# A change to a kernel

A Trainium2 kernel in raw Bass. Each change is traced through the code before it is run; then its result is given, and at the end why.

## The inputs

From the reference program:

~~~python
kernel_name = 'mk_xattn_ffn_d2_seqx_r4_fa2ed1'
~~~

The reference program's inputs, by name, type and shape:

~~~text
x: float32 [4, 1024, 256]
ctx_768: float32 [4, 77, 192]
mask_BxS2_bk0: bool [4, 77]
mask_BxS2_bf1: bool [4, 77]
L0_xattn_ln_x_g: float32 [192]
L0_xattn_ln_x_b: float32 [192]
L0_xattn_ln_l_g: float32 [256]
L0_xattn_ln_l_b: float32 [256]
L0_xattn_qn_g: float32 [64]
L0_xattn_kn_g: float32 [64]
L0_xattn_Wq: float32 [256, 256]
L0_xattn_Wkv: float32 [512, 192]
L0_xattn_Wlkv: float32 [512, 256]
L0_xattn_Wo: float32 [256, 256]
L0_xattn_bo: float32 [256]
L0_ffn_router_w: float32 [8, 256]
L0_ffn_w1: float32 [8, 1024, 256]
L0_ffn_b1: float32 [8, 1024]
L0_ffn_w2: float32 [8, 256, 1024]
L0_ffn_b2: float32 [8, 256]
L1_xattn_Wq: float32 [256, 256]
L1_xattn_Wk: float32 [192, 256]
L1_xattn_Wv: float32 [192, 256]
L1_xattn_Wo: float32 [256, 256]
L1_ffn_gate_w: float32 [256, 8]
L1_ffn_w1: float32 [8, 256, 512]
L1_ffn_w2: float32 [8, 256, 512]
L1_ffn_w3: float32 [8, 512, 256]
~~~

## The kernel

This version passes the check below. Parts that the changes do not touch are left out, as marked.

~~~python
from contextlib import ExitStack
import concourse.bass as bass
from concourse import mybir
F32 = mybir.dt.float32
F16 = mybir.dt.float16
I32 = mybir.dt.int32
U32 = mybir.dt.uint32
U8 = mybir.dt.uint8
ALU = mybir.AluOpType
ACT = mybir.ActivationFunctionType
AX = mybir.AxisListType
P = 128
B = 4
S = 1024
T = B * S // P
TB = S // P
D = 256
# ... lines 18 to 27 left out
E = 8
# ... lines 29 to 35 left out
    def sb(self, name, shape, dt=F32):
        return self.stack.enter_context(self.nc.sbuf_tensor(name, shape, dt))
    def ps(self, name, shape, dt=F32):
        return self.stack.enter_context(self.nc.psum_tensor(name, shape, dt))
    def sem(self, name):
        handle = self.nc.alloc_semaphore(name=name)
        self.own.append(handle)
        return handle
# ... lines 44 to 49 left out
def setup(nc, mem, g):
    g.x = mem.sb("x_sb", [P, T, D])
    g.ident = mem.sb("ident", [P, P])
    g.ident16 = mem.sb("ident16", [P, P], F16)
    g.ones = mem.sb("ones", [P, P])
    g.neghalf = mem.sb("neghalf", [P, 64])
    g.stats = mem.sb("stats", [P, T, 6])
    g.mean = mem.sb("mean", [P, T])
    g.rstd = mem.sb("rstd", [P, T])
    g.gain = mem.sb("gain", [P, HD0])
# ... lines 60 to 66 stand in the diff
    g.consts = mem.sem("consts")
    g.stat_steps, g.stat_roots = mem.sem("stat_steps"), mem.sem("stat_roots")
# ... lines 69 to 74 stand in the diff
    with ExitStack() as st:
        m = Mem(nc, st)
# ... lines 77 to 108 left out
        v_step, p_step = m.sem("c_v_step"), m.sem("c_p_step")
# ... lines 110 to 118 left out
        def _(sp):
            sp.dma_start(ctx[:], a["ctx"].rearrange("b m d -> m b d")).then_inc(ld_ctx, 16)
            sp.wait_ge(ld_w, 32)
            for i in range(B):
                sp.dma_start(g.x[:, i * TB:(i + 1) * TB, :],
                             a["x"][i * S:(i + 1) * S, :].rearrange("(t p) d -> p t d", p=P)).then_inc(g.x_in[i], 16)
# ... lines 125 to 133 left out
        def _(act):
# ... lines 135 to 153 left out
            act.activation(lnT[:, 0], tr[:, 2, 0:B * M].rearrange("p (b m) -> p b m", b=B), ACT.Identity,
                           bias=bx[:, 0:1], scale=gx[:, 0:1]).then_inc(ev, 1)
# ... lines 156 to 178 left out
        def _(pool):
# ... lines 180 to 185 left out
            for t in (g.ident, g.ident16):
                pool.affine_select(out=t[:], in_=t[:], compare_op=ALU.not_equal, fill=1.0, base=0,
                                   pattern=[[-1, P]], channel_multiplier=1).then_inc(g.consts, 1)
            pool.wait_ge(g.consts, 4)
            pool.memset(g.v1[:], 0.0).then_inc(made, 1)
            pool.affine_select(out=own2[:], in_=g.ones[:, 0:8], compare_op=ALU.is_ge, fill=0.0, base=0,
                               pattern=[[-HD1, 8]], channel_multiplier=1).then_inc(made, 1)
            pool.wait_ge(made, 2)
            pool.affine_select(out=own[:], in_=own2[:], compare_op=ALU.is_ge, fill=0.0, base=HD1 - 1,
                               pattern=[[HD1, 8]], channel_multiplier=-1).then_inc(made, 1)
# ... lines 196 to 203 left out
        def _(dve):
# ... lines 205 to 271 left out
        def _(pe):
# ... lines 273 to 280 left out
            def turn(src, k0):
                for b in range(B):
                    pe.transpose(tr[:, k0, b * M:(b + 1) * M], src[:, b, 0:P], g.ident[0:M, 0:M])
                    last = pe.transpose(tr[0:DC - P, k0 + 1, b * M:(b + 1) * M], src[:, b, P:DC],
                                        g.ident[0:M, 0:M])
                last.then_inc(t_done, 1)
# ... lines 287 to 335 left out
def attention0(nc, g, a):
# ... lines 337 to 341 left out
    EACH = TB * B // E
    KEYS = S + MP
    pieces_head = {3: 0, 6: 1}
    BESIDE = (1, 2, 4, 7, 8, 11, 12, 14, 15)
# ... lines 346 to 348 left out
    with ExitStack() as st:
# ... lines 350 to 378 left out
        py = hi[:, 1, :].rearrange("p (c d) -> p c d", c=2)
# ... lines 380 to 399 left out
        acc_done, den_done, r_done, inv_done = m.sem("a_acc"), m.sem("a_den"), m.sem("a_r"), m.sem("a_inv")
# ... lines 401 to 403 left out
        w_ld, w_kept = ([m.sem(f"a_{n}{i}") for i in range(2)] for n in ("w_ld", "w_kept"))
# ... lines 405 to 432 left out
        def outputs_before(b, j):
            return UNITS * b - 2 + sum(at < j for at in OUT_AT)
        @block.sync
# ... lines 436 to 442 stand in the diff
                sp.dma_start(home, made[:]).then_inc(second_kept, 16)
            for i, gate in enumerate((a["routerT"], a["gate"])):
                sp.dma_start(g.gw[:, i], gate.rearrange("(k p) e -> p k e", p=P)).then_inc(g.cleared, 16)
            def fetch(j):
                src, first = g.pieces[0][j % EACH]
# ... lines 448 to 450 left out
            def keep(j):
                first = g.pieces[0][j % EACH][1]
                sp.wait_ge(w_lo, j + 1)
                sp.dma_start(g.parts[0][:, :, j // EACH, first:first + PIECE], split[:, j % 2]).then_inc(w_kept[j % 2], 16)
# ... lines 455 to 462 left out
            for j in range(TB * B):
# ... lines 464 to 466 left out
                b, at = divmod(j - 2, len(BESIDE))
# ... lines 468 to 474 left out
            for i in range(2):
                sp.wait_ge(w_kept[i], 16 * (TB * B // 2 + 1))
        @block.tensor
        def _(pe):
# ... lines 479 to 615 left out
        def _(act):
            def gain_and_shift(t):
# ... lines 618 to 620 left out
                for k in range(2):
                    last = act.activation(lnT[:, t % 2, k, :], zT_of(t)[:, k, :], ACT.Identity, bias=bl[:, k:k + 1],
                                          scale=gl[:, k:k + 1])
# ... lines 624 to 639 left out
            def parts_out(t):
                act.wait_ge(t3_done, t + 1)
                at = t % TB * P
# ... lines 643 to 648 left out
            def exponentials(n):
# ... lines 650 to 659 left out
                bias = g.shift[:, B:B + 1] if k < TB else cshift[:, b:b + 1]
# ... lines 661 to 714 left out
        def _(pool):
# ... lines 716 to 729 left out
        def _(dve):
# ... lines 731 to 761 left out
            def sum_up(n):
# ... lines 763 to 766 left out
                if k == 1:
                    if U >= 2:
                        dve.wait_ge(den_done, U - 1)
                    dve.tensor_tensor(acc[:, U % 2], pr[:, (n - 1) % 4], pr[:, n % 4], ALU.add).then_inc(acc_done, 1)
                else:
                    dve.wait_ge(acc_done, TB * U + k - 1)
                    r = rows(k)
                    dve.tensor_tensor(acc[0:r, U % 2], acc[0:r, U % 2], pr[0:r, n % 4], ALU.add).then_inc(acc_done, 1)
            def normalise(u):
                dve.wait_ge(inv_done, u + 1)
                dve.wait_ge(ou_done, u + 1)
                dve.tensor_tensor(oT[:, u % 2, :], raw_o[:, u % 2, :], rden[:, u % 2, :], ALU.mult).then_inc(o_done, 1)
            def output_low(u):
                dve.wait_ge(o_hi, u + 1)
                dve.tensor_tensor(o16[:, 1, u % 2], oT[:, u % 2], o16[:, 0, u % 2], ALU.subtract).then_inc(o_lo, 1)
            def residual(x):
# ... lines 783 to 787 left out
                dve.scalar_tensor_tensor(xt, y_bank(x), 1.0 / WS, xt, ALU.mult, ALU.add).then_inc(x_done, 1)
# ... lines 789 to 791 left out
            def weight_low(q):
                dve.wait_ge(w_hi, q + 1)
                dve.scalar_tensor_tensor(split[:, q % 2, 1, :], raw[:, q % 2, :], WS, split[:, q % 2, 0, :],
                                         ALU.mult, ALU.subtract).then_inc(w_lo, 1)
# ... lines 796 to 842 left out
C = 2
BLOCKS = (2 * B * S + E * (P - 1)) // P
PAIRS = (2 * B * S // P - E) // C
# ... lines 846 to 851 stand in the diff
LAST = (B - 1) * TB
def bring_home(eng, g, layer, e):
    if e > 0:
        eng.wait_ge(g.w_home[layer], 32 * e)
    first = 0
    for home in g.homes:
        n = home.shape[3]
        eng.dma_start(home[:, :, e, :], g.parts[layer][:, :, e, first:first + n]).then_inc(g.w_home[layer], 16)
        first += n
def route(nc, g, layer):
    R = 4
    COLS = 2 * T
    WAYS = 8
    SETS = COLS // WAYS
    with ExitStack() as st:
        m = Mem(nc, st)
# ... lines 868 to 895 stand in the diff
        prk = m.ps(nm("prk"), [P, 512])
# ... lines 897 to 937 stand in the diff
                pe.wait_ge(z_done, t + 1)
                if t >= 2:
                    pe.wait_ge(ev, t - 1)
                for k in range(2):
                    last = pe.transpose(pz[t % 2][:, k, :], z[:, t % R, k * P:(k + 1) * P], g.ident[:])
                last.then_inc(t_done, 1)
            def logits(t):
                b, r = divmod(t, TB)
                pe.wait_ge(ev, t + 1)
                if b >= 2 and r == 0:
                    pe.wait_ge(chosen, b - 1)
# ... lines 949 to 952 left out
            turn(0)
            for t in range(1, T):
# ... lines 955 to 972 stand in the diff
            def copy_out(t):
                act.wait_ge(t_done, t + 1)
                if t >= 2:
                    act.wait_ge(lg_done, t - 1)
                act.copy(zTs[:, t % 2], pz[t % 2][:, 0:2, :]).then_inc(ev, 1)
            def token_high(t):
                if t % TB == 0:
                    act.wait_ge(g.x_home, 16 * (B * layer + t // TB + 1))
                act.copy(parts[:, t, 0:D], z[:, t % R, :]).then_inc(hi_done, 1)
            def exponentials(b):
                ts = slice(b * TB, (b + 1) * TB)
                act.wait_ge(shifted, b + 1)
                act.activation(ex[:, ts, :], l2[:, ts, :], ACT.Exp).then_inc(ex_done, 1)
                act.activation(e1[:, ts], sm[:, ts], ACT.Exp).then_inc(ex_done, 1)
            for t in range(T):
                copy_out(t)
                token_high(t)
# ... lines 990 to 1013 stand in the diff
                if t >= R:
                    dve.wait_ge(t_done, t - R + 1)
                dve.tensor_scalar(z[:, t % R, :], g.x[:, t, :], g.mean[:, t:t + 1], g.rstd[:, t:t + 1],
                                  ALU.subtract, ALU.mult).then_inc(z_done, 1)
# ... lines 1018 to 1022 left out
            def step(ins):
                n[0] += 1
                ins.then_inc(v_step, 1)
                dve.wait_ge(v_step, n[0])
            def choose(b):
                ts = slice(b * TB, (b + 1) * TB)
                dve.wait_ge(lg_done, (b + 1) * TB)
                step(dve.tensor_copy(lg[:, ts, :].rearrange("p t e -> p (t e)"), plg[b % 2][:, 0:TB * E]))
                for src, top, oh in ((lg, m0, oh0), (l2, m1, oh1)):
                    step(dve.tensor_reduce(top[:, ts], src[:, ts, :], AX.X, ALU.max))
                    step(dve.tensor_tensor(wk[:, ts, :], src[:, ts, :], over_e(top[:, ts], TB), ALU.is_equal))
                    step(dve.tensor_tensor(wk2[:, ts, :], wk[:, ts, :], over_t(rev[:], TB), ALU.mult))
                    step(dve.tensor_reduce(r0[:, ts], wk2[:, ts, :], AX.X, ALU.max))
                    step(dve.tensor_tensor(oh[:, ts, :], over_t(rev[:], TB), over_e(r0[:, ts], TB), ALU.is_equal))
# ... lines 1037 to 1048 stand in the diff
                ts = slice(b * TB, (b + 1) * TB)
                dve.wait_ge(ex_done, 2 * b + 2)
                step(dve.tensor_reduce(den[:, ts], ex[:, ts, :], AX.X, ALU.add))
# ... lines 1052 to 1058 stand in the diff
            for t in range(T):
                token_low(t)
# ... lines 1061 to 1063 left out
                        dve.wait_ge(g.stat_roots, 3 + 2 * layer)
                    center(t + R)
# ... lines 1066 to 1077 stand in the diff
            step(dve.tensor_scalar(pairsi[:], blocksi[:], 1, None, ALU.logical_shift_right))
            step(dve.tensor_scalar(oddi[:], blocksi[:], 1, None, ALU.bitwise_and))
# ... lines 1080 to 1082 left out
            step(dve.tensor_tensor_scan(cum_odd[:], g.ones[:, 0:E], odd[:], 0.0, ALU.mult, ALU.add))
            step(dve.tensor_scalar(limit[:], pairs[:], float(C * P), None, ALU.mult))
            step(dve.scalar_tensor_tensor(base[:], cum_pairs[:], float(C * P), limit[:], ALU.mult, ALU.subtract))
# ... lines 1086 to 1092 stand in the diff
            step(dve.tensor_tensor(lg[:], lg[:], wk2, ALU.add))
            for k, oh in enumerate((oh0, oh1)):
                step(dve.tensor_tensor(wk2, oh[:], lg[:], ALU.mult))
# ... lines 1096 to 1132 stand in the diff
            step(dve.tensor_reduce(odd_col[:], after[:], AX.X, ALU.add))
            step(dve.tensor_scalar(odd_col[:], odd_col[:], float(E - 1), None, ALU.min))
            step(dve.tensor_tensor(tiles[:], tiles[:], over_t(pair_end[:], NT), ALU.is_ge))
            step(dve.tensor_reduce(ecol[:], tiles[:], AX.X, ALU.add))
# ... lines 1137 to 1145 stand in the diff
    KINDS = 3
    PIECES = KINDS * E
# ... lines 1148 to 1151 left out
    cols = [1 if one else C for one in single]
    per = [4 if one else 2 for one in single]
    alone = [sum(single[:i]) for i in range(NT)]
    column = [C * PAIRS + alone[i] if single[i] else C * (i - alone[i]) for i in range(NT)]
    blocks = [sum(cols[:i]) for i in range(NT + 1)]
    landed = [16 * sum(cols[i % 2:i + 1:2]) for i in range(NT)]
# ... lines 1158 to 1165 left out
    def out_free(i, c):
        return next((blocks[j] + d + 1 for j in reversed(range(i)) for d in range(cols[j]) if out_of(j, d) == out_of(i, c)), 0)
# ... lines 1168 to 1174 stand in the diff
        hh = m.sb(nm("hh"), [P, 2, NF, C * P], F16)
        hl = m.sb(nm("hl"), [P, 2, NF, C * P], F16)
        ysb = m.sb(nm("ysb"), [P, 2, C, D])
        if layer == 0:
            b1 = m.sb(nm("b1"), [P, E, NF])
            b2 = m.sb(nm("b2"), [P, E, D])
# ... lines 1181 to 1187 stand in the diff
        flat = g.x[:].rearrange("p t d -> p (t d)")
        own_w = flat[:, 4 * PIECE:8 * PIECE].bitcast(F16).rearrange("p (s o n) -> p s o n", s=2, o=2)
        own_ld = [m.sem(nm(f"own_w{i}")) for i in range(2)]
        if layer == 0:
            raw = flat[:, 0:2 * PIECE].rearrange("p (s n) -> p s n", s=2)
            split = flat[:, 2 * PIECE:4 * PIECE].bitcast(F16).rearrange("p (s o n) -> p s o n", s=2, o=2)
            w_ld, w_kept = ([m.sem(f"x_{n}{i}") for i in range(2)] for n in ("w_ld", "w_kept"))
# ... lines 1195 to 1201 left out
        def expert_of(eng, i):
            n = PAIRS + alone[i] if single[i] else i - alone[i]
            return eng.value_load(g.expert[0:1, n:n + 1], min_val=0, max_val=E - 1)
# ... lines 1205 to 1213 left out
        def _(sp):
            def fetch_own(i):
                k = alone[i]
                if k >= 2:
                    sp.wait_ge(up_done, 2 * blocks[i - 3])
# ... lines 1219 to 1225 left out
            if layer == 0:
                sp.dma_start(b1[:], a["b1"]).then_inc(w_kept[0], 16)
            sp.wait_ge(t_done, 2)
            if layer == 0:
                sp.dma_start(b2[:], a["b2"].partition_broadcast(P)).then_inc(w_kept[1], 16)
# ... lines 1231 to 1235 left out
            for i in range(NT):
                j = i - FIRST_PIECE
                if layer == 0 and 0 <= j < PIECES:
                    first = g.pieces[1][j % KINDS][1]
                    sp.wait_ge(w_lo, j + 1)
                    sp.dma_start(g.parts[1][:, :, j // KINDS, first:first + PIECE], split[:, j % 2]
                                 ).then_inc(w_kept[j % 2], 16)
# ... lines 1243 to 1246 left out
            if layer == 0:
                for i in range(2):
                    sp.wait_ge(w_kept[i], 16 * (PIECES // 2 + 1))
            sp.wait_ge(g.w_home[layer], 32 * E)
        @block.gpsimd
        def _(pool):
# ... lines 1253 to 1258 stand in the diff
            def add_rows(i):
                s = i % 2
                if i > 0:
                    pool.wait_ge(sto[1 - s], landed[i - 1])
                for c in range(cols[i]):
                    pool.wait_ge(yev, blocks[i] + c + 1)
# ... lines 1265 to 1271 stand in the diff
                    gather(i + 3)
                add_rows(i)
            for i in (NT - 2, NT - 1):
                pool.wait_ge(sto[i % 2], landed[i])
        @block.tensor
        def _(pe):
            def turn(i):
                s = i % 2
                pe.wait_ge(ld[s], landed[i])
                if i >= 2:
                    pe.wait_ge(zev, i - 1)
                for c in range(cols[i]):
                    for k in range(4):
                        last = pe.transpose(pz[s][:, k, c * P:(c + 1) * P], zt[:, s, c, k * P:(k + 1) * P], g.ident16[:])
                last.then_inc(t_done, 1)
            def weights_up(i, e, wp, k, f):
                if not single[i]:
                    return up_w(wp, e, k, f)
                first = g.up_at(k, f)
                return own_w[:, alone[i] % 2, wp, first:first + P]
            def up(i, e):
# ... lines 1293 to 1296 left out
                    pe.wait_ge(g.w_home[layer], e * 32 + 32)
                elif i == WATCHED:
# ... lines 1299 to 1304 stand in the diff
                    for f in range(per[i]):
                        n = 0
# ... lines 1307 to 1312 left out
            def down(i, c, e):
                if c == 0:
                    pe.wait_ge(hi_done, len(units(i)) // cols[i] * blocks[i + 1])
                    pe.wait_ge(lo_done, len(units(i)) // cols[i] * blocks[i + 1])
# ... lines 1317 to 1322 left out
                                         start=(n == 0), stop=(n == 3 * NF - 1))
                        n += 1
# ... lines 1325 to 1331 stand in the diff
                    up(i + 1, e[i + 1])
                if i + 2 < NT:
# ... lines 1334 to 1340 left out
            if layer == 0:
                pe.wait_ge(yev, BLOCKS)
# ... lines 1343 to 1346 left out
        def _(act):
            def weight_high(j):
                act.wait_ge(w_ld[j % 2], 16 * (j // 2 + 1))
                act.wait_ge(w_kept[j % 2], 16 * (j // 2 + 1))
                act.mul(split[:, j % 2, 0, :], raw[:, j % 2, :], WS).then_inc(w_hi, 1)
            def activate(i, q, e):
# ... lines 1353 to 1355 left out
                act.wait_ge(up_done, 2 * blocks[i] + q + 1)
# ... lines 1357 to 1370 left out
            if layer == 0:
                act.wait_ge(w_kept[0], 16)
# ... lines 1373 to 1382 left out
        def _(dve):
            def weight_low(j):
# ... lines 1385 to 1395 stand in the diff
                    dve.wait_ge(lo_done, n - DEEP + 1)
                dve.wait_ge(act_done, n + 1)
                dve.wait_ge(up_done, 2 * blocks[i] + cols[i] + q + 1)
                dve.scalar_tensor_tensor(hidden(gt, n), ph[:, bank_of(i, cols[i] + q)], 1.0 / WS, hidden(h32, n),
                                         ALU.mult, ALU.mult).then_inc(g_done, 1)
            def low(i, q):
# ... lines 1402 to 1404 left out
                dve.wait_ge(hi_done, n + 1)
                own = (slice(None), i % 2, slice(per[i] * q, per[i] * q + per[i]), slice(0, cols[i] * P))
# ... lines 1407 to 1425 stand in the diff
                    else:
                        dve.tensor_scalar(ysb[:, i % 2, c, :], y[:, 0, :], share, 1.0 / WS,
# ... lines 1428 to 1446 left out
            dve.wait_ge(yev, BLOCKS)
def attention1(nc, g, a, at):
# ... lines 1449 to 1451 left out
    C = 4
    SUMMARY = TB + LAG + 3
    with ExitStack() as st:
# ... lines 1455 to 1475 left out
        s_done, add_done, max_done, sub_done, e_done = (m.sem("b_" + n) for n in ("s", "add", "max", "sub", "e"))
# ... lines 1477 to 1481 left out
        ld = [m.sem(f"b_ld{i}") for i in range(2)]
# ... lines 1483 to 1495 left out
        def _(sp):
            src = g.rows[0][0:B * S, :].rearrange("(t p) d -> p t d", p=P)
            for r in range(2):
                sp.dma_start(g.x[:, r:r + 1, :], src[:, r:r + 1, :]).then_inc(ld[r], 16)
# ... lines 1500 to 1511 left out
        def _(pe):
# ... lines 1513 to 1582 left out
        def _(act):
# ... lines 1584 to 1626 left out
        def _(pool):
# ... lines 1628 to 1645 left out
        def _(dve):
# ... lines 1647 to 1661 left out
            def tile_stats(base, b0, c):
                t = base + c
                dve.wait_ge(ld[c % 2], 16 * (TB // 2) * b0 + 16 * (c // 2) + 16)
                dve.wait_ge(g.consts, 4)
                dve.bn_stats(stats[:, c % R, :], g.x[:, bass.ds(t, 1), :]).then_inc(seen, 1)
            def body(base, b0, c, live):
# ... lines 1668 to 1670 left out
                if live(c - 1):
# ... lines 1672 to 1677 left out
                    dve.tensor_tensor(s[:, i].rearrange("p (n j) m -> p n j m", n=C),
                                      psc[:, :, 0:4 * M].rearrange("p n (j m) -> p n j m", m=M),
                                      at.bias[:, bass.ds(b0 + (c - 1) // TB, 1), :].rearrange("p (n o) m -> p n o m", n=1)
                                      .to_broadcast([P, C, 4, M]), ALU.add).then_inc(add_done, 1)
                d = c - LAG - 1
                if live(d):
# ... lines 1684 to 1686 left out
                    dve.tensor_tensor(xt, xt, back[:, 0:D].rearrange("p (o d) -> p o d", o=1), ALU.add).then_inc(x_done, 1)
                    dve.wait_ge(x_done, t + 1)
                    dve.bn_stats(g.stats[:, bass.ds(t, 1), :], xt).then_inc(st_done, 1)
                if live(c - 3):
                    i, t = (c - 3) % SLOT, base + c - 3
                    dve.wait_ge(e_done, t + 1)
                    dve.tensor_reduce(sm[:, i, :], s[:, i], AX.X, ALU.add).then_inc(sum_done, 1)
# ... lines 1694 to 1735 left out
def program(nc, a, out):
    g = Names()
# ... lines 1738 to 1744 stand in the diff
               for i, n in enumerate((4 * PIECE, 3 * PIECE))]
    g.second = [nc.dram_tensor(f"second_{n}", shape, F32, kind="Internal").ap()
# ... lines 1747 to 1752 left out
    with ExitStack() as whole:
        mem = Mem(nc, whole)
        setup(nc, mem, g)
        with ExitStack() as st:
            m = Mem(nc, st)
            g.ctxT = m.sb("ctxT", [P, 2, B, MP])
            g.k1 = m.sb("k1_made", [P, B, 2, 2, M])
            g.v1 = m.sb("v1_made", [M, B, H1, 32])
# ... lines 1761 to 1767 stand in the diff
            g.bo = m.sb("bo_row", [P, D])
            g.wo = m.sb("wo_parts", [P, 2, 2, D], F16)
# ... lines 1770 to 1775 stand in the diff
            wB = Mem(nc, st).sb("weights_b", [P, 2, E, (F0 // P) * D], F16)
            g.homes = [wA, wB]
# ... lines 1778 to 1782 left out
        with ExitStack() as st:
            m = Mem(nc, st)
            at = Names()
# ... lines 1786 to 1810 left out
~~~

## The check

Each version is built for the chip and then run in the instruction-level simulator with its race detector on. The run must end, and the outputs must be finite and agree with the reference within bounds. A version can fail by a data race, a semaphore race, a deadlock, NaN or inf, wrong values, a read of memory that it has not written, or a refusal by the build. The simulator fills memory that was never written with NaN and refuses most reads of bytes that still belong to an earlier tile.

## Change 1, to the kernel above

~~~diff
--- before.py
+++ after.py
@@ -60,7 +60,6 @@
     g.shift = mem.sb("shift", [P, B + 1])
     g.expert = mem.sb("expert", [1, NT], I32)
     g.slot_token = mem.sb("slot_token", [P, BLOCKS], U32)
-    g.slot_weight = mem.sb("slot_weight", [P, BLOCKS])
     g.cleared = mem.sem("cleared")
     g.marked = mem.sem("marked")
     g.x_in = [mem.sem(f"x_in{b}") for b in range(B)]
@@ -69,6 +68,7 @@
     g.stat_tmp = mem.sb("stat_tmp", [P, 4, T])
     g.stat_ve = mem.sb("stat_ve", [P, T])
     g.gw = mem.sb("gate_rows", [P, 2, 2, E])
+    g.zld = [[mem.sem(f"zld{layer}_{i}") for i in range(2)] for layer in range(2)]
     g.x_home = mem.sem("x_home")
     g.w_home = [mem.sem(f"w_home{i}") for i in range(2)]
 def attention0_inputs(nc, g, a):
@@ -436,7 +436,7 @@
         def _(sp):
             sp.wait_ge(g.marked, 1)
             for spare, done in zip(g.spare, w_kept):
-                sp.dma_start(spare.rearrange("(c p) d -> p c d", p=P), g.blank[:]).then_inc(done, 16)
+                sp.dma_start(spare.rearrange("(c p) d -> p c d", p=P), g.blank[:, :, 0:D]).then_inc(done, 16)
             sp.dma_start(g.zrows[B * S:B * S + SPARE, :].rearrange("(c p) d -> p c d", p=P), g.blank[:].bitcast(F16)
                          ).then_inc(g.cleared, 16)
             for home, made in zip(g.second, (g.k1, g.v1, g.bias1)):
@@ -846,6 +846,7 @@
 NT = PAIRS + BLOCKS - C * PAIRS
 PIECE = 1024
 SPARE = C * P
+HALFWAY = B * S // 2
 SINGLES_FROM = 2 * PAIRS - NT
 AHEAD = 5
 AFTER = 2
@@ -868,28 +869,33 @@
         nm = g.name
         z = m.sb(nm("z"), [P, R, D])
         parts = g.x[:].bitcast(F16)
-        lane_hot = [m.sb(nm(f"lane_hot{i}"), [P, WAYS, P]) for i in range(2)]
-        block_hot = [m.sb(nm(f"block_hot{i}"), [P, WAYS, 2, BLOCKS]) for i in range(2)]
-        apart = m.sb(nm("apart"), [P, WAYS, P])
+        lane_hot = [m.sb(nm(f"lane_hot{i}"), [P, P, WAYS], F16) for i in range(2)]
+        same = [m.sb(nm(f"same{i}"), [P, BLOCKS, WAYS], F16) for i in range(2)]
+        block_hot = [m.sb(nm(f"block_hot{i}"), [P, BLOCKS, WAYS], F16) for i in range(2)]
         zTs = m.sb(nm("zTs"), [P, 2, 2, P])
         gw = g.gw[:, layer]
-        upper = m.sb(nm("upper"), [P, P])
+        upper = m.sb(nm("upper"), [P, P], F16)
+        ones16 = m.sb(nm("ones16"), [P, P], F16)
+        fresh = m.sb(nm("fresh"), [P, E, T + 1])
         rev = m.sb(nm("rev"), [P, E])
         tiles = m.sb(nm("tiles"), [P, NT, E])
         after, ecol, odd_col = m.sb(nm("after"), [P, NT, E]), m.sb(nm("ecol"), [P, NT]), m.sb(nm("odd_col"), [P, NT])
-        lanes = m.sb(nm("lanes"), [P, P])
-        blocks = m.sb(nm("blocks"), [P, BLOCKS])
+        lanes = m.sb(nm("lanes"), [P, P, WAYS], F16)
+        blocks = m.sb(nm("blocks"), [P, BLOCKS, WAYS], F16)
         spare = m.sb(nm("spare"), [P, BLOCKS + BLOCKS % C])
         ids = m.sb(nm("ids"), [P, 2, T])
         lg, l2, oh0 = (m.sb(nm(f"r{i}"), [P, T, E]) for i in range(3))
-        oh1, wk, wk2 = (lane_hot[0][:, 2 * i:2 * i + 2, :].rearrange("p w (t e) -> p (w t) e", e=E) for i in range(3))
+        oh1, wk, wk2, dense, first = (m.sb(nm(f"w{i}"), [P, T, E])[:] for i in range(5))
+        both = m.sb(nm("both"), [P, E, T + 1], F16)
         ex = m.sb(nm("ex"), [P, T, E])
         m0, m1, r0, e1, sm, den = (m.sb(nm(f"c{i}"), [P, T]) for i in range(6))
-        slot, lane, place, block_of, low8, token, share = (m.sb(nm(f"s{i}"), [P, 2, T]) for i in range(7))
-        sloti, lanei, low8i = (m.sb(nm(f"si{i}"), [P, 2, T], I32) for i in range(3))
+        slot, share = (m.sb(nm(f"s{i}"), [P, 2, T]) for i in range(2))
+        place, block_of, token = (m.sb(nm(f"h{i}"), [P, 2, T], F16) for i in range(3))
+        sloti, lanei = (m.sb(nm(f"si{i}"), [P, 2, T], I32) for i in range(2))
+        some, empty = (m.sb(nm(f"f{i}"), [P, BLOCKS]) for i in range(2))
         pairs, odd, limit, base, away = (m.sb(nm(f"e{i}"), [P, E]) for i in range(5))
         cum_pairs, cum_odd, pair_end, odd_end = (m.sb(nm(f"cum{i}"), [P, E]) for i in range(4))
-        passed = m.sb(nm("passed"), [P, T + 1, E])
+        passed = m.sb(nm("passed"), [P, E, T + 1], F16)
         cnti, blocksi, pairsi, oddi = (m.sb(nm(f"ei{i}"), [P, E], I32) for i in range(4))
         pz = [m.ps(nm(f"pz{i}"), [P, 4, P]) for i in range(2)]
         plg = [m.ps(nm(f"plg{i}"), [P, 512]) for i in range(2)]
@@ -897,41 +903,74 @@
         ptot = m.ps(nm("ptot"), [P, 512])
         pinv = m.ps(nm("pinv"), [P, 512])
         z_done, hi_done, lo_done = m.sem(nm("z_")), m.sem(nm("hi")), m.sem(nm("lo"))
-        chosen, shifted, lanes_known = (m.sem(nm(n)) for n in ("chosen", "shifted", "lanes_known"))
+        chosen, shifted, weighed, spread = (m.sem(nm(n)) for n in ("chosen", "shifted", "weighed", "spread"))
+        slots_known = m.sem(nm("slots_known"))
         scanned = m.sem(nm("scanned"))
         t_done, ev, lg_done, p_step = m.sem(nm("t")), m.sem(nm("ev")), m.sem(nm("lg")), m.sem(nm("p"))
         v_step, ex_done, rk_done = m.sem(nm("v")), m.sem(nm("ex")), m.sem(nm("rk"))
         stored = m.sem(nm("stored"))
-        apart_done, lane_act, lane_dve, same_done, block_done, inv_done = (
-            m.sem(nm(n)) for n in ("apart", "lane_a", "lane_v", "same", "blk", "inv"))
+        lane_done, same_done, block_done, inv_done = (m.sem(nm(n)) for n in ("lane", "same", "blk", "inv"))
         recycle(nc, g, m)
         block = st.enter_context(nc.Block())
+        def over_e(x, n=T):
+            return x.rearrange("p (t o) -> p t o", o=1).to_broadcast([P, n, E])
+        def over_t(x, n=T, p=P):
+            return x.rearrange("p (o e) -> p o e", o=1).to_broadcast([p, n, E])
         @block.sync
         def _(sp):
             def store(b):
                 sp.wait_ge(lo_done, TB * (b + 1))
-                sp.dma_start(g.zrows[b * S:(b + 1) * S, :].rearrange("(t p) d -> p t d", p=P),
+                sp.dma_start(g.zrows[b * S:(b + 1) * S, 0:2 * D].rearrange("(t p) d -> p t d", p=P),
                              parts[:, b * TB:(b + 1) * TB, :]).then_inc(stored, 16)
+            def store_shares(b):
+                sp.wait_ge(spread, 3 * b + 3)
+                sp.dma_start(g.zrows[b * S:(b + 1) * S, 2 * D:2 * D + 2 * E].rearrange("(t p) d -> p t d", p=P),
+                             dense[:].bitcast(F16)[:, b * TB:(b + 1) * TB, :]).then_inc(stored, 16)
             bring_home(sp, g, layer, 0)
             for b in range(B):
                 store(b)
+                if b > 0:
+                    store_shares(b - 1)
                 if 1 + b < AHEAD:
                     bring_home(sp, g, layer, 1 + b)
-            sp.wait_ge(stored, 16 * B)
+            store_shares(B - 1)
+            sp.wait_ge(stored, 32 * B)
             sp.wait_ge(g.x_home, 16 * B * (layer + 1))
         @block.gpsimd
         def _(pool):
             roots(pool, g, 3 + 2 * layer, LAST, T)
-            pool.memset(passed[:, 0, :], 0.0).then_inc(p_step, 1)
-            pool.affine_select(out=upper[:], in_=g.ones[:], compare_op=ALU.is_gt, fill=0.0, base=0,
+            pool.iota(rev[:], pattern=[[-1, E]], base=E, channel_multiplier=0,
+                      allow_small_or_imprecise_dtypes=True).then_inc(p_step, 1)
+            pool.memset(both[:, :, 0:1], 0.0).then_inc(p_step, 1)
+            pool.memset(ones16[:], 1.0).then_inc(p_step, 1)
+            pool.memset(fresh[:], 1.0).then_inc(p_step, 1)
+            pool.wait_ge(p_step, 4)
+            pool.memset(fresh[:, :, 0:1], 0.0).then_inc(p_step, 1)
+            pool.affine_select(out=upper[:], in_=ones16[:], compare_op=ALU.is_gt, fill=0.0, base=0,
                                pattern=[[1, P]], channel_multiplier=-1).then_inc(p_step, 1)
             for out, pattern, start, by_row in (
-                    (rev[:], [[-1, E]], E, 0), (tiles[:, 0:PAIRS], [[C, PAIRS], [0, E]], 0, 0),
-                    (tiles[:, PAIRS:NT], [[1, NT - PAIRS], [0, E]], C * PAIRS, 0), (lanes[:], [[1, P]], 0, 0),
-                    (blocks[:], [[P, BLOCKS]], 0, 0), (spare[:], [[0, (BLOCKS + 1) // C], [P, C]], B * S, 1),
-                    (ids[:], [[0, 2], [P, T]], -B * S, 1)):
+                    (tiles[:, 0:PAIRS], [[C, PAIRS], [0, E]], 0, 0),
+                    (tiles[:, PAIRS:NT], [[1, NT - PAIRS], [0, E]], C * PAIRS, 0),
+                    (lanes[:], [[1, P], [0, WAYS]], 0, 0), (blocks[:], [[P, BLOCKS], [0, WAYS]], 0, 0),
+                    (spare[:], [[0, (BLOCKS + 1) // C], [P, C]], B * S - HALFWAY, 1),
+                    (ids[:], [[0, 2], [P, T]], -HALFWAY, 1)):
                 pool.iota(out, pattern=pattern, base=start, channel_multiplier=by_row,
                           allow_small_or_imprecise_dtypes=True).then_inc(p_step, 1)
+            def spread_shares(b):
+                ts = slice(b * TB, (b + 1) * TB)
+                pool.wait_ge(weighed, b + 1)
+                for k, oh in enumerate((oh0, oh1)):
+                    pool.tensor_tensor((first, dense)[k][:, ts, :], oh[:, ts, :], over_e(share[:, k, ts], TB), ALU.mult
+                                       ).then_inc(spread, 1)
+                pool.wait_ge(spread, 3 * b + 2)
+                pool.tensor_tensor(dense[:, ts, :], dense[:, ts, :], first[:, ts, :], ALU.add).then_inc(spread, 1)
+            for b in range(B):
+                spread_shares(b)
+            pool.wait_ge(slots_known, 1)
+            pool.wait_ge(stored, 32 * B)
+            for c in range(C):
+                at = bass.IndirectOffsetOnAxis(ap=g.slot_token[:, c:c + 1], axis=0)
+                pool.indirect_dma_start(g.zt[:, 0, c, :], None, g.zrows, at).then_inc(g.zld[layer][0], 16)
         @block.tensor
         def _(pe):
             def turn(t):
@@ -955,18 +994,19 @@
                 turn(t)
                 logits(t - 1)
             logits(T - 1)
-            pe.wait_ge(p_step, 9)
+            pe.wait_ge(p_step, 6)
             pe.wait_ge(chosen, B)
-            pe.matmul(prk[:, 0:T * E], upper[:], lane_hot[0][:, 2:4, :].rearrange("p w n -> p (w n)"), start=True, stop=False)
-            pe.wait_ge(scanned, E)
-            pe.matmul(prk[:, 0:T * E], g.ones[:], passed[:, 0:T, :].rearrange("p t e -> p (t e)"), start=False, stop=True)
-            pe.matmul(ptot[:, 0:E], g.ones[:], passed[:, T, :], start=True, stop=True).then_inc(rk_done, 1)
+            ranks = prk[:, 0:T * E].rearrange("p (e t) -> p e t", t=T)
+            pe.matmul(ranks, upper[:], both[:, :, 1:T + 1], start=True, stop=False)
+            pe.wait_ge(scanned, 1)
+            pe.matmul(ptot[:, 0:E], ones16[:], passed[:, :, T], start=True, stop=True)
+            pe.matmul(ranks, ones16[:], passed[:, :, 0:T], start=False, stop=True).then_inc(rk_done, 1)
             for c in range(COLS):
                 n, w = divmod(c, WAYS)
                 if w == 0:
-                    pe.wait_ge(lane_dve if n % 2 else lane_act, n // 2 + 1)
-                    pe.wait_ge(block_done, 2 * n + 2)
-                pe.matmul(pinv[:, 0:2 * BLOCKS], lane_hot[n % 2][:, w, :], block_hot[n % 2][:, w].rearrange("p h n -> p (h n)"),
+                    pe.wait_ge(lane_done, n + 1)
+                    pe.wait_ge(block_done, n + 1)
+                pe.matmul(pinv[:, 0:BLOCKS], lane_hot[n % 2][:, :, w], block_hot[n % 2][:, :, w],
                           start=(c == 0), stop=(c == COLS - 1)).then_inc(inv_done, 1)
         @block.scalar
         def _(act):
@@ -990,24 +1030,6 @@
                 if t >= TB and t % TB == AFTER + 2:
                     exponentials(t // TB - 1)
             exponentials(B - 1)
-            act.wait_ge(p_step, 9)
-            act.wait_ge(lanes_known, 1)
-            for n in range(0, SETS, 2):
-                if n:
-                    act.wait_ge(lane_act, n // 2)
-                for w in range(WAYS):
-                    c = n * WAYS + w
-                    last = act.activation(apart[:, w, :], lanes[:], ACT.Abs,
-                                          bias=lane[:].rearrange("p k t -> p (k t)")[:, c:c + 1])
-                last.then_inc(apart_done, 1)
-                act.wait_ge(apart_done, n // 2 + 1)
-                if n:
-                    act.wait_ge(inv_done, WAYS * (n - 1))
-                act.activation(lane_hot[0][:], apart[:], ACT.Relu, bias=g.ones[:, 0:1], scale=-1.0).then_inc(lane_act, 1)
-        def over_e(x, n=T):
-            return x.rearrange("p (t o) -> p t o", o=1).to_broadcast([P, n, E])
-        def over_t(x, n=T, p=P):
-            return x.rearrange("p (o e) -> p o e", o=1).to_broadcast([p, n, E])
         @block.vector
         def _(dve):
             def center(t):
@@ -1037,12 +1059,13 @@
                     if src is lg:
                         step(dve.scalar_tensor_tensor(l2[:, ts, :], oh0[:, ts, :], MASKED, lg[:, ts, :],
                                                       ALU.mult, ALU.add))
-                dve.tensor_tensor(wk[:, ts, :], oh0[:, ts, :], oh1[:, ts, :], ALU.add).then_inc(chosen, 1)
+                dve.tensor_tensor(both[:].rearrange("p e t -> p t e")[:, b * TB + 1:(b + 1) * TB + 1, :], oh0[:, ts, :], oh1[:, ts, :], ALU.add).then_inc(chosen, 1)
                 if b == B - 1:
                     dve.wait_ge(chosen, B)
-                    for e in range(E):
-                        dve.tensor_tensor_scan(passed[:, 1:T + 1, e], g.ones[:, 0:T], wk[:, :, e], 0.0,
-                                               ALU.mult, ALU.add).then_inc(scanned, 1)
+                    dve.wait_ge(p_step, 5)
+                    dve.tensor_tensor_scan(passed[:].rearrange("p e t -> p (e t)"), fresh[:].rearrange("p e t -> p (e t)"),
+                                           both[:].rearrange("p e t -> p (e t)"), 0.0, ALU.mult, ALU.add
+                                           ).then_inc(scanned, 1)
                 step(dve.tensor_tensor(l2[:, ts, :], lg[:, ts, :], over_e(m0[:, ts], TB), ALU.subtract))
                 dve.tensor_tensor(sm[:, ts], m1[:, ts], m0[:, ts], ALU.subtract).then_inc(shifted, 1)
             def weigh(b):
@@ -1052,7 +1075,7 @@
                 step(dve.tensor_scalar(den[:, ts], den[:, ts], 1e-9, 1.0, ALU.mult, ALU.add))
                 step(dve.tensor_tensor(den[:, ts], den[:, ts], e1[:, ts], ALU.add))
                 step(dve.reciprocal(share[:, 0, ts], den[:, ts]))
-                step(dve.tensor_tensor(share[:, 1, ts], share[:, 0, ts], e1[:, ts], ALU.mult))
+                dve.tensor_tensor(share[:, 1, ts], share[:, 0, ts], e1[:, ts], ALU.mult).then_inc(weighed, 1)
             dve.wait_ge(g.stat_roots, 2 + 2 * layer)
             for t in range(R):
                 center(t)
@@ -1066,12 +1089,14 @@
                 if t == 1:
                     summarise(dve, g, 3 + 2 * layer, LAST, T, False)
                 if t == 2:
-                    dve.wait_ge(p_step, 9)
+                    dve.wait_ge(p_step, 1)
                 if t >= TB and t % TB == AFTER:
                     choose(t // TB - 1)
                 if t >= TB and t % TB == AFTER + 3:
                     weigh(t // TB - 1)
             choose(B - 1)
+            dve.wait_ge(p_step, 12)
+            step(dve.scalar_tensor_tensor(token[:], ids[:], 0.0, ids[:], ALU.is_ge, ALU.add))
             dve.wait_ge(rk_done, 1)
             step(dve.tensor_scalar(cnti[:], ptot[:, 0:E], float(P - 1), None, ALU.add))
             step(dve.tensor_scalar(blocksi[:], cnti[:], P.bit_length() - 1, None, ALU.logical_shift_right))
@@ -1086,7 +1111,7 @@
             step(dve.tensor_scalar(away[:], cum_pairs[:], cum_pairs[:, E - 1:E], float(-C * P), ALU.subtract, ALU.mult))
             step(dve.tensor_tensor(odd[:], cum_odd[:], odd[:], ALU.subtract))
             step(dve.scalar_tensor_tensor(away[:], odd[:], float(P), away[:], ALU.mult, ALU.add))
-            ranks = prk[:, 0:T * E].rearrange("p (t e) -> p t e", e=E)
+            ranks = prk[:, 0:T * E].rearrange("p (e t) -> p t e", t=T)
             step(dve.tensor_tensor(wk2, ranks, over_t(limit[:]), ALU.is_ge))
             step(dve.tensor_tensor(wk2, wk2, over_t(away[:]), ALU.mult))
             step(dve.tensor_tensor(lg[:], ranks, over_t(base[:]), ALU.add))
@@ -1096,37 +1121,35 @@
                 step(dve.tensor_reduce(slot[:, k, :], wk2, AX.X, ALU.add))
             step(dve.tensor_copy(sloti[:], slot[:]))
             step(dve.tensor_scalar(lanei[:], sloti[:], P - 1, None, ALU.bitwise_and))
-            dve.tensor_scalar(lane[:], lanei[:], -1.0, None, ALU.mult).then_inc(lanes_known, 1)
-            dve.wait_ge(lanes_known, 1)
-            step(dve.tensor_tensor(block_of[:], slot[:], lane[:], ALU.add))
+            step(dve.tensor_tensor(block_of[:], sloti[:], lanei[:], ALU.subtract))
             step(dve.tensor_copy(place[:], lanei[:]))
-            step(dve.tensor_scalar(low8i[:], sloti[:], C * P - 1, None, ALU.bitwise_and))
-            step(dve.tensor_scalar(low8[:], low8i[:], -1.0, None, ALU.mult))
-            step(dve.tensor_tensor(token[:], ids[:], low8[:], ALU.add))
-            weigh(B - 1)
+            def of_set(x, n):
+                return x[:].rearrange("p k t -> p (k t)")[:, n * WAYS:(n + 1) * WAYS]
             def per_column(x, n, width):
-                return x[:].rearrange("p k t -> p (k t)")[:, n * WAYS:(n + 1) * WAYS].rearrange(
-                    "p (w o) -> p w o", o=1).to_broadcast([P, WAYS, width])
-            def per_lane(x, width):
-                return x[:].rearrange("p (o n) -> p o n", o=1).to_broadcast([P, WAYS, width])
+                return of_set(x, n).rearrange("p (o w) -> p o w", o=1).to_broadcast([P, width, WAYS])
             def same_block(n):
-                if n >= 2:
-                    dve.wait_ge(inv_done, WAYS * (n - 1))
-                dve.tensor_tensor(block_hot[n % 2][:, :, 0, :], per_lane(blocks, BLOCKS), per_column(block_of, n, BLOCKS),
-                                  ALU.is_equal).then_inc(same_done, 1)
-                if n % 2:
-                    dve.tensor_tensor(lane_hot[1][:], per_lane(lanes, P), per_column(place, n, P), ALU.is_equal
-                                      ).then_inc(lane_dve, 1)
+                dve.tensor_tensor(same[n % 2][:], blocks[:], per_column(block_of, n, BLOCKS), ALU.is_equal
+                                  ).then_inc(same_done, 1)
             same_block(0)
             for i in range(SETS):
-                hot = block_hot[i % 2]
+                if i >= 2:
+                    dve.wait_ge(inv_done, WAYS * (i - 1))
+                dve.tensor_tensor(lane_hot[i % 2][:], lanes[:], per_column(place, i, P), ALU.is_equal).then_inc(lane_done, 1)
                 dve.wait_ge(same_done, i + 1)
-                dve.tensor_tensor(hot[:, :, 1, :], hot[:, :, 0, :], per_column(share, i, BLOCKS), ALU.mult
-                                  ).then_inc(block_done, 1)
-                dve.tensor_tensor(hot[:, :, 0, :], hot[:, :, 0, :], per_column(token, i, BLOCKS), ALU.mult
+                dve.tensor_tensor(block_hot[i % 2][:], same[i % 2][:], per_column(token, i, BLOCKS), ALU.mult
                                   ).then_inc(block_done, 1)
                 if i + 1 < SETS:
+                    if i >= 1:
+                        dve.wait_ge(block_done, i)
                     same_block(i + 1)
+                if i == 0:
+                    weigh(B - 1)
+            dve.wait_ge(inv_done, COLS)
+            found = pinv[:, 0:BLOCKS]
+            step(dve.scalar_tensor_tensor(empty[:], found, 0.0, spare[:, 0:BLOCKS], ALU.is_equal, ALU.mult))
+            step(dve.scalar_tensor_tensor(some[:], found, 0.0, empty[:], ALU.is_gt, ALU.subtract))
+            dve.scalar_tensor_tensor(g.slot_token[:], found, float(HALFWAY), some[:], ALU.add, ALU.subtract
+                                     ).then_inc(slots_known, 1)
             step(dve.tensor_scalar(pair_end[:], cum_pairs[:], float(C), None, ALU.mult))
             step(dve.tensor_scalar(odd_end[:], cum_odd[:], pair_end[:, E - 1:E], None, ALU.add))
             step(dve.tensor_tensor(after[:], tiles[:], over_t(odd_end[:], NT), ALU.is_ge))
@@ -1137,9 +1160,6 @@
             step(dve.scalar_tensor_tensor(ecol[:], ecol[:], float(E), ecol[:], ALU.is_lt, ALU.mult))
             step(dve.tensor_tensor(ecol[:], ecol[:], odd_col[:], ALU.add))
             step(dve.tensor_copy(g.expert[:], ecol[0:1, :]))
-            dve.wait_ge(inv_done, COLS)
-            step(dve.tensor_tensor(g.slot_token[:], pinv[:, 0:BLOCKS], spare[:, 0:BLOCKS], ALU.add))
-            step(dve.tensor_copy(g.slot_weight[:], pinv[:, BLOCKS:2 * BLOCKS]))
 def experts(nc, g, a, layer):
     F = F0 if layer == 0 else F1
     NF = F // P
@@ -1168,7 +1188,8 @@
     with ExitStack() as st:
         m = Mem(nc, st)
         nm = g.name
-        zt = m.sb(nm("zt"), [P, 2, C, 2 * D], F16)
+        zt = g.zt
+        shares = m.sb(nm("shares"), [P, 4, C])
         zTs = m.sb(nm("zTt"), [P, 2, 4, C * P], F16)
         h32 = m.sb(nm("h32"), [P, DEEP, C * C * P])
         gt = m.sb(nm("g32"), [P, DEEP, C * C * P]) if layer else None
@@ -1181,7 +1202,8 @@
         pz = [m.ps(nm(f"pzt{i}"), [P, 4, C * P], F16) for i in range(2)]
         ph = m.ps(nm("ph"), [P, 4, C * C * P])
         py = [m.ps(nm(f"pyt{i}"), [P, 2, D]) for i in range(C)]
-        ld = [m.sem(nm(f"zld{i}")) for i in range(2)]
+        ld = g.zld[layer]
+        kept = m.sem(nm("kept"))
         sto = [m.sem(nm(f"yst{i}")) for i in range(2)]
         t_done, zev = m.sem(nm("tt")), m.sem(nm("zev"))
         ybias = m.sem_if(layer == 0, nm("yb"))
@@ -1253,6 +1275,7 @@
             def gather(i):
                 if i >= 2:
                     pool.wait_ge(t_done, i - 1)
+                    pool.wait_ge(kept, i - 1)
                 for c in range(cols[i]):
                     at = bass.IndirectOffsetOnAxis(ap=g.slot_token[:, column[i] + c:column[i] + c + 1], axis=0)
                     pool.indirect_dma_start(zt[:, i % 2, c, :], None, g.zrows, at).then_inc(ld[i % 2], 16)
@@ -1265,7 +1288,7 @@
                     at = bass.IndirectOffsetOnAxis(ap=g.slot_token[:, column[i] + c:column[i] + c + 1], axis=0)
                     pool.indirect_dma_start(g.rows[layer], at, ysb[:, s, c, :], None, compute_op=ALU.add
                                             ).then_inc(sto[s], 16)
-            for i in range(3):
+            for i in range(1, 3):
                 gather(i)
             for i in range(NT):
                 if i + 3 < NT:
@@ -1299,6 +1322,8 @@
                     pe.wait_ge(g.w_home[layer], 32 * E)
                 pe.wait_ge(zev, i + 1)
                 for q in range(2 * cols[i]):
+                    if i == 0 and q == 2:
+                        turn(1)
                     if bank_free(i, q):
                         pe.wait_ge(act_done if layer == 0 or q < cols[i] else g_done, bank_free(i, q))
                     out = parted(ph[:, bank_of(i, q)], i)
@@ -1325,7 +1350,6 @@
                 last.then_inc(dn_done, 1)
             e = {i: expert_of(pe, i) for i in range(2)}
             turn(0)
-            turn(1)
             up(0, e[0])
             for i in range(NT):
                 if i + 1 < NT:
@@ -1385,11 +1409,17 @@
                 dve.wait_ge(w_hi, j + 1)
                 dve.scalar_tensor_tensor(split[:, j % 2, 1, :], raw[:, j % 2, :], WS, split[:, j % 2, 0, :],
                                          ALU.mult, ALU.subtract).then_inc(w_lo, 1)
+            e = {}
             def evacuate(i):
                 dve.wait_ge(t_done, i + 1)
                 if finished(i):
                     dve.wait_ge(up_done, 2 * finished(i))
                 dve.tensor_copy(zTs[:, i % 2, :, 0:cols[i] * P], pz[i % 2][:, :, 0:cols[i] * P]).then_inc(zev, 1)
+                dve.wait_ge(ld[i % 2], landed[i])
+                e[i] = expert_of(dve, i)
+                of_expert = zt[:].bitcast(F32)[:, i % 2, 0:cols[i], D:D + E]
+                dve.tensor_copy(shares[:, i % 4, 0:cols[i]].rearrange("p (c o) -> p c o", o=1),
+                                of_expert[:, :, bass.ds(e[i], 1)]).then_inc(kept, 1)
             def gated(i, q):
                 n = blocks[i] + q
                 if n >= DEEP:
@@ -1407,19 +1437,18 @@
                 dve.tensor_tensor(hl[own], parted(hidden(gt if layer else h32, n), i), hh[own], ALU.subtract
                                   ).then_inc(lo_done, 1)
             def result(i):
-                if layer == 0:
-                    if i == 0:
-                        dve.wait_ge(w_kept[1], 16)
-                    e = expert_of(dve, i)
+                if layer == 0 and i == 0:
+                    dve.wait_ge(w_kept[1], 16)
+                dve.wait_ge(kept, i + 1)
                 if i >= 2:
                     dve.wait_ge(sto[i % 2], landed[i - 2])
                 for c in range(cols[i]):
-                    share = g.slot_weight[:, column[i] + c:column[i] + c + 1]
+                    share = shares[:, i % 4, c:c + 1]
                     y = py[out_of(i, c)]
                     dve.wait_ge(dn_done, blocks[i] + c + 1)
                     if layer == 0:
                         dve.scalar_tensor_tensor(ysb[:, i % 2, c:c + 1, :], y[:, 0:1, :], 1.0 / WS,
-                                                 b2[:, bass.ds(e, 1), :], ALU.mult, ALU.add).then_inc(ybias, 1)
+                                                 b2[:, bass.ds(e[i], 1), :], ALU.mult, ALU.add).then_inc(ybias, 1)
                         dve.wait_ge(ybias, blocks[i] + c + 1)
                         dve.tensor_scalar(ysb[:, i % 2, c, :], ysb[:, i % 2, c, :], share, None, ALU.mult
                                           ).then_inc(yev, 1)
@@ -1738,7 +1767,7 @@
     g.phase = "e0_"
     g.retired = []
     g.name = lambda x: g.phase + x
-    g.zrows = nc.dram_tensor("token_parts", [B * S + SPARE, 2 * D], F16, kind="Internal").ap()
+    g.zrows = nc.dram_tensor("token_parts", [B * S + SPARE, 2 * D + 2 * E], F16, kind="Internal").ap()
     g.rows = [nc.dram_tensor("token_rows", [B * S + SPARE, D], F32, kind="Internal").ap(), out]
     g.spare = [r[B * S:B * S + SPARE, :] for r in g.rows]
     g.parts = [nc.dram_tensor(f"weight_parts{i}", [P, 2, E, n], F16, kind="Internal").ap()
@@ -1761,7 +1790,7 @@
             g.bias1 = m.sb("bias1_made", [P, B, M])
             g.kctx = m.sb("kctx", [P, 2, 2 * B, MP], F16)
             g.vctx = m.sb("vctx", [M, B, D])
-            g.blank = m.sb("blank", [P, C, D])
+            g.blank = m.sb("blank", [P, C, D + E])
             g.wqkv = m.sb("wqkv_parts", [P, 2, 2, 3 * D], F16)
             g.gl = m.sb("gl", [P, 2])
             g.bl = m.sb("bl", [P, 2])
@@ -1770,6 +1799,7 @@
             attention0_inputs(nc, g, a)
             attention0(nc, g, a)
         wA = mem.sb("weights_a", [P, 2, E, 2 * F0], F16)
+        g.zt = mem.sb("gathered", [P, 2, C, 2 * D + 2 * E], F16)
         def block_of(w, part, e, offset, n):
             return w[:, part, bass.ds(e, 1), offset:offset + n].rearrange("p o n -> p (o n)")
         with ExitStack() as st:
~~~

### Trace

1. The diff, hunk by hunk.
   - `g.slot_weight` goes. `g.zld` arrives: two semaphores for each layer, on `mem`.
   - `g.blank` is sliced to `0:D` for the spare rows and used whole for `zrows`.
   - `HALFWAY` = 2048.
   - Route buffers: `lane_hot`, `same`, `block_hot`, `lanes`, `blocks`, `upper`, `ones16`, `both` and `passed` are F16. `oh1`, `wk`, `wk2`, `dense` and `first` get their own F32 [P, T, E]. `fresh` is F32 [P, E, T+1].
   - Sync: `store_shares` writes the new 2E columns of `zrows`.
   - Pool: `p_step` is recounted. `spread_shares` and the first gather are added.
   - PE: F16 rank matmuls into `prk` in (e t) order, `ptot`, and a narrower `pinv`.
   - ACT: the lane_hot work goes.
   - DVE: `both`, one scan, `token`, `ranks` re-viewed, the one-hot loop, `slot_token`.
   - Experts: `zt` is `g.zt`, with `shares`, `kept`, `turn(1)` moved into `up(0)`, and gathers from 1.
   - Program: wider `zrows`, `blank` and `g.zt`.

2. Sizes. T = 32, E = 8, BLOCKS = (8192 + 1016)//128 = 71, PAIRS = (64-8)//2 = 28, NT = 28+71-56 = 43. In route, `apart` (4096 bytes) goes, `lane_hot` falls from 8192 to 4096, and `same` plus `block_hot` take 4544 against 9088. The five new F32 buffers add 5120 and `fresh` adds 1056; the net is a fall or near it. `g.zt` is 2\*2\*528\*2 = 4224 bytes, now also held through attention1, whose total cannot be formed.

3. `p_step`: `rev` 1, `both` column 2, `ones16` 3, `fresh` 4, a wait at 4, `fresh` column 5, `upper` 6, then six iotas reach 12. DVE waits 1 for `rev`, 5 before the scan and 12 before `token`; PE waits 6 before `upper`. Each reader's wait covers its buffer.

4. Does F16 lose a slot? `lanes` reach 127. `blocks` reach 70\*128 = 8960, a multiple of 128 that F16 holds. `ids` run from -2048 to 2047, and `token` = ids + (ids >= 0) runs -2048..-1 and 1..2048, all exact. For an empty slot `found` is 0, `empty` = `spare` (from 2048), `some` = -spare, and the result is 4096 and up, a spare row. For found = 1, the result is 1+2048-1 = 2048. For found = -2048 it is 0. The encoding is right.

5. The scan. `fresh` is 0 at t = 0 of each expert, where `both` is also 0, so the state restarts eight times. `passed[:, :, 0:T]` is the exclusive prefix and `passed[:, :, T]` the total, at most 32. PE waits `chosen` at B and `scanned` at 1. On PE, `both[:, :, 1:T+1]` is [128, 8, 32], and its output view is `prk[:, 0:T * E].rearrange("p (e t) -> p e t", t=T)`, also [128, 8, 32]. Rank (e, t) therefore sits at column 32e + t. The `start=False` matmul follows on the same columns.

6. How does DVE read that bank? The hunk gives `ranks = prk[:, 0:T * E].rearrange("p (e t) -> p e t", t=T)`, which is [128, 8, 32]. The next printed line is `dve.tensor_tensor(wk2, ranks, over_t(limit[:]), ALU.is_ge)`. `wk2` is `m.sb(..., [P, T, E])[:]`, so [128, 32, 8]. `over_t(limit[:])` returns `.to_broadcast([p, n, E])` with n = T = 32, so [128, 32, 8]. The operands are [128, 32, 8], [128, 8, 32] and [128, 32, 8]. No rearrangement to "p t e" stands between. Two instructions later `dve.tensor_tensor(lg[:], ranks, over_t(base[:]), ALU.add)` has the same disagreement, with `lg` [128, 32, 8].

7. What follows from step 6? The removed line viewed `prk` as "p (t e) -> p t e", giving [128, 32, 8] and agreeing. Elsewhere the printed instructions match shapes even at equal counts: `back[:, 0:D].rearrange("p (o d) -> p o d", o=1)` to meet `xt`, `lg[:, ts, :].rearrange("p t e -> p (t e)")` to meet `plg`, `shares` given a trailing `o`. Those rearrangements would do nothing if only counts were compared, so a shape check by the builder is likely; it is not printed. If only the flat order of 256 elements counted, element (t, e) at 8t + e would take rank column 8t + e, which is expert (8t+e)//32 and tile (8t+e)%32. At t = 1, e = 0 that is column 8: expert 0, tile 8, instead of expert 0, tile 1. Slots would collide and the one-hot sums would mix tokens. Neither reading leaves a correct kernel.

8. Shares. `spread_shares(b)` waits `weighed` at b+1, writes `first` and `dense`, waits `spread` at 3b+2 and adds. Sync waits 3b+3; last value 12. `weigh(B - 1)` runs at i = 0 of the DVE loop, before `slots_known`, and pool reaches `slots_known` after it, so no cycle. `stored` gets 8 DMAs, 128 = 32\*B, and only the total is waited for in the printed lines. `dense` bitcast to F16 gives 16 columns at 512..527, and DVE reads `zt` as F32 at `D:D + E` = 256..263, the same bytes.

9. One-hot loop. `lane_hot[i % 2]` at i = 2 waits `inv_done` 8, the eight matmuls of set 0. `same[0]` is rewritten for set 2 at i = 1 after `block_done` 1, which follows its reader. Closed.

10. Experts. Gather 0 runs in route after `slots_known` and `stored` 128, raising `zld[layer][0]` to 32 = `landed[0]`. Gather 2 waits `t_done` 1 and `kept` 1, so DVE has copied slot 0 and its wait on `ld[0]` at 32 precedes the next increments. `turn(1)` comes at q = 2 of `up(0)`; the first two q need `zev` 1, which `evacuate(0)` gives after `t_done` 1 alone. Sync's `t_done` 2 then follows once the first expert's weights are home; route has fetched experts 0 to 4. `shares` rotates through four slots. Nothing here fails.

11. Forecast. The semaphores and the token encoding trace through. The certain fault is `ranks` at [128, 8, 32] against [128, 32, 8] operands, on every schedule and in both layers. It is met while instructions are being made, before simulation, so a refusal by the build is expected first; wrong values are the alternative if shapes are compared only by count.

Verdict before the run: the build refuses it (chance of passing: 4 in 100).

### Result

The version produced NaN or inf.

~~~text
NonfiniteError: e0_w3 has 54 nan elements, 0.32958984375%
~~~

## Trying a fix

`e0_w3` is `dense` in layer 0. The percentage makes 54 a part of 16384 elements, which is 128 * 8 * 16: one batch of `dense[:].bitcast(F16)` in `store_shares`. Each token has two nonzero shares, so 2048 low halves of F32 mantissas per batch are read as F16. About one in 32 has all five exponent bits set, near 64 in all. The shares are finite; the F16 view added by the change is not. The gathers would carry the same patterns through `zrows` and `zt`. The repair can move these rows as F32: finite F16 pairs cannot set all eight F32 exponent bits, so the token parts stay finite too. Of the readers of `zt`, only the PE then needs an F16 view. The run also shows that the build did not refuse the `ranks` of step 6; its view is stated as "p t e" before its first use.

~~~diff
--- before.py
+++ after.py
@@ -438,5 +438,5 @@
             for spare, done in zip(g.spare, w_kept):
                 sp.dma_start(spare.rearrange("(c p) d -> p c d", p=P), g.blank[:, :, 0:D]).then_inc(done, 16)
-            sp.dma_start(g.zrows[B * S:B * S + SPARE, :].rearrange("(c p) d -> p c d", p=P), g.blank[:].bitcast(F16)
+            sp.dma_start(g.zrows[B * S:B * S + SPARE, :].rearrange("(c p) d -> p c d", p=P), g.blank[:]
                          ).then_inc(g.cleared, 16)
             for home, made in zip(g.second, (g.k1, g.v1, g.bias1)):
@@ -921,10 +921,10 @@
             def store(b):
                 sp.wait_ge(lo_done, TB * (b + 1))
-                sp.dma_start(g.zrows[b * S:(b + 1) * S, 0:2 * D].rearrange("(t p) d -> p t d", p=P),
-                             parts[:, b * TB:(b + 1) * TB, :]).then_inc(stored, 16)
+                sp.dma_start(g.zrows[b * S:(b + 1) * S, 0:D].rearrange("(t p) d -> p t d", p=P),
+                             g.x[:, b * TB:(b + 1) * TB, :]).then_inc(stored, 16)
             def store_shares(b):
                 sp.wait_ge(spread, 3 * b + 3)
-                sp.dma_start(g.zrows[b * S:(b + 1) * S, 2 * D:2 * D + 2 * E].rearrange("(t p) d -> p t d", p=P),
-                             dense[:].bitcast(F16)[:, b * TB:(b + 1) * TB, :]).then_inc(stored, 16)
+                sp.dma_start(g.zrows[b * S:(b + 1) * S, D:D + E].rearrange("(t p) d -> p t d", p=P),
+                             dense[:, b * TB:(b + 1) * TB, :]).then_inc(stored, 16)
             bring_home(sp, g, layer, 0)
             for b in range(B):
@@ -1112,4 +1112,5 @@
             step(dve.tensor_tensor(odd[:], cum_odd[:], odd[:], ALU.subtract))
             step(dve.scalar_tensor_tensor(away[:], odd[:], float(P), away[:], ALU.mult, ALU.add))
+            ranks = prk[:, 0:T * E].rearrange("p (e t) -> p t e", t=T)
             ranks = prk[:, 0:T * E].rearrange("p (e t) -> p t e", t=T)
             step(dve.tensor_tensor(wk2, ranks, over_t(limit[:]), ALU.is_ge))
@@ -1306,5 +1307,6 @@
                 for c in range(cols[i]):
                     for k in range(4):
-                        last = pe.transpose(pz[s][:, k, c * P:(c + 1) * P], zt[:, s, c, k * P:(k + 1) * P], g.ident16[:])
+                        last = pe.transpose(pz[s][:, k, c * P:(c + 1) * P],
+                                            zt[:].bitcast(F16)[:, s, c, k * P:(k + 1) * P], g.ident16[:])
                 last.then_inc(t_done, 1)
             def weights_up(i, e, wp, k, f):
@@ -1418,5 +1420,5 @@
                 dve.wait_ge(ld[i % 2], landed[i])
                 e[i] = expert_of(dve, i)
-                of_expert = zt[:].bitcast(F32)[:, i % 2, 0:cols[i], D:D + E]
+                of_expert = zt[:, i % 2, 0:cols[i], D:D + E]
                 dve.tensor_copy(shares[:, i % 4, 0:cols[i]].rearrange("p (c o) -> p c o", o=1),
                                 of_expert[:, :, bass.ds(e[i], 1)]).then_inc(kept, 1)
@@ -1768,5 +1770,5 @@
     g.retired = []
     g.name = lambda x: g.phase + x
-    g.zrows = nc.dram_tensor("token_parts", [B * S + SPARE, 2 * D + 2 * E], F16, kind="Internal").ap()
+    g.zrows = nc.dram_tensor("token_parts", [B * S + SPARE, D + E], F32, kind="Internal").ap()
     g.rows = [nc.dram_tensor("token_rows", [B * S + SPARE, D], F32, kind="Internal").ap(), out]
     g.spare = [r[B * S:B * S + SPARE, :] for r in g.rows]
@@ -1800,5 +1802,5 @@
             attention0(nc, g, a)
         wA = mem.sb("weights_a", [P, 2, E, 2 * F0], F16)
-        g.zt = mem.sb("gathered", [P, 2, C, 2 * D + 2 * E], F16)
+        g.zt = mem.sb("gathered", [P, 2, C, D + E])
         def block_of(w, part, e, offset, n):
             return w[:, part, bass.ds(e, 1), offset:offset + n].rearrange("p o n -> p (o n)")
~~~

Every DMA that touches the shares now names F32 on both sides, with the same bytes, sizes and semaphore counts; the PE's F16 slices stop at column 512, before the shares. The restated `ranks` view meets `wk2` and `lg` as tile by expert. Risks are a left-out use of `zrows` or `zt` in F16 columns, and a later fault that the first stop hid, such as a race around the early gather or `turn(1)`. Those orderings held in the trace, so a pass is likely. Chance of passing: 78 in 100.

The patched version passed the check.

The run confirms that F32 rows end the NaN stop with the early gather, `turn(1)` and the share columns kept; it was the simulator's run, not a chip's. Those hunks move the same bytes in the same order, so they quiet the check and give up nothing. The added `ranks` line changes nothing: change 1's DVE hunk already views `prk` as "p (e t) -> p t e", and the patch only repeats that line. The try was wrong to take over the `ranks` of step 6. No further place needs mending.

## Why change 1 failed

The deciding rule comes from the message: the simulator judges finiteness in the dtype of the access, not in the dtype that the bytes were written as. Before the change no F32 value shared a row with the F16 parts: `zrows` held only token parts, and the weights stayed in `g.slot_weight` as F32. On a chip, a copy with equal dtypes is no cast by the Trainium skill's page "DMA: Bandwidth & Descriptors", so likely only the checker objects.

The trace in hindsight. Step 8 passed over the cause. It noted "`dense` bitcast to F16 gives 16 columns at 512..527" and closed on "the same bytes", assuming that a copy's element type cannot matter. The listed check on NaN, together with F32 fractions read as F16, would have raised the question. Step 10 likewise did not ask what the F16 gather into `g.zt` carries.

Step 6 is false. It quotes the PE's view, "p (e t) -> p e t", as the one that DVE uses. The DVE hunk of change 1 prints `ranks = prk[:, 0:T * E].rearrange("p (e t) -> p t e", t=T)`, which is [128, 32, 8] and agrees with `wk2`, `lg` and the `over_t` operands; element (t, e) is read from column 32e + t, where step 5 places it. The mismatch that steps 7 and 11 build on is therefore not in the code, and neither the refusal nor the wrong values they forecast follow.

To carry over. When a change packs F32 data into an F16 row by `bitcast`, check every DMA that reads it under the narrow type: a checker that tests finiteness by access dtype can see NaN in mantissa halves although the bytes are only moved.
